# Attention pipeline: alternating PSUM tiles for the score tiles of the first iterations and the mask tiles of the last ones

A Trainium2 kernel in raw Bass, reviewed for correctness before it was run.

## The reference

~~~python
import numpy as np
import jax
import jax.numpy as jnp
def _softmax(x, axis=-1):
    return jax.nn.softmax(x, axis=axis)
def _gelu(x):
    return jax.nn.gelu(x, approximate=True)
def _silu(x):
    return jax.nn.silu(x)
def _sigmoid(x):
    return jax.nn.sigmoid(x)
def _layernorm(x, axis=-1, eps=1e-05):
    m = jnp.mean(x, axis=axis, keepdims=True)
    v = jnp.var(x, axis=axis, keepdims=True)
    return (x - m) / jnp.sqrt(v + eps)
def _scatter_add(tgt, idx, src, axis=0):
    return tgt.at[idx].add(src)
def _segment_sum(src, seg, n):
    return jax.ops.segment_sum(src, seg, n)
kernel_name = 'mk_adaln_d1_jaxref_r8_fbd7e8'
def setup_inputs(seed: int=0):
    np.random.seed(seed)
    _w = jnp.asarray
    def _L0_attn_setup():
        import jax, jax.numpy as jnp
        import numpy as np
        HIDDEN = 128
        HEADS = 16
        HEAD_DIM = HIDDEN // HEADS
        SPARSITY_RATIO = 0.5
        key = jax.random.key(seed)
        ks = jax.random.split(key, 6)
        B, S = (2, 256)
        lim = float(np.sqrt(6.0 / (HIDDEN + HIDDEN)))
        x = jax.random.normal(ks[0], (B, S, HIDDEN), dtype=jnp.float32)
        Wq = jax.random.uniform(ks[1], (HIDDEN, HIDDEN), minval=-lim, maxval=lim, dtype=jnp.float32)
        Wk = jax.random.uniform(ks[2], (HIDDEN, HIDDEN), minval=-lim, maxval=lim, dtype=jnp.float32)
        Wv = jax.random.uniform(ks[3], (HIDDEN, HIDDEN), minval=-lim, maxval=lim, dtype=jnp.float32)
        Wo = jax.random.uniform(ks[4], (HIDDEN, HIDDEN), minval=-lim, maxval=lim, dtype=jnp.float32)
        bo = jnp.zeros((HIDDEN,), dtype=jnp.float32)
        adaptive_threshold = jnp.asarray(0.1, dtype=jnp.float32)
        return {'x': x, 'Wq': Wq, 'Wk': Wk, 'Wv': Wv, 'Wo': Wo, 'bo': bo, 'adaptive_threshold': adaptive_threshold}
    _L0_attn_in = _L0_attn_setup()
    def _L0_ffn_setup():
        import jax, jax.numpy as jnp
        import numpy as np
        B, T, C, H, E = (1, 32, 128, 256, 8)
        STD = 0.02
        key = jax.random.key(seed)
        ks = jax.random.split(key, 8)
        f32 = jnp.float32
        return {'x': jax.random.normal(ks[0], (B, T, C), f32), 'up': jax.random.normal(ks[1], (E, H, C), f32) * STD, 'gate': jax.random.normal(ks[2], (E, H, C), f32) * STD, 'down': jax.random.normal(ks[3], (E, C, H), f32) * STD, 'router': jax.random.normal(ks[4], (E, C), f32) * STD, 'w_up_s': jax.random.normal(ks[5], (H, C), f32) * STD, 'w_gate_s': jax.random.normal(ks[6], (H, C), f32) * STD, 'w_down_s': jax.random.normal(ks[7], (C, H), f32) * STD}
    _L0_ffn_in = _L0_ffn_setup()
    _L0_c = _w((lambda *s: np.random.randn(*s).astype(np.float32) * 0.05)(2, 128))
    _L0_wmod = _w((lambda *s: np.random.randn(*s).astype(np.float32) * 0.05)(128, 6 * 128) * 128 ** (-0.5))
    _d = {'L0_attn_x': _L0_attn_in['x'], 'L0_attn_Wq': _L0_attn_in['Wq'], 'L0_attn_Wk': _L0_attn_in['Wk'], 'L0_attn_Wv': _L0_attn_in['Wv'], 'L0_attn_Wo': _L0_attn_in['Wo'], 'L0_attn_bo': _L0_attn_in['bo'], 'L0_attn_adaptive_threshold': _L0_attn_in['adaptive_threshold'], 'L0_ffn_up': _L0_ffn_in['up'], 'L0_ffn_gate': _L0_ffn_in['gate'], 'L0_ffn_down': _L0_ffn_in['down'], 'L0_ffn_router': _L0_ffn_in['router'], 'L0_ffn_w_up_s': _L0_ffn_in['w_up_s'], 'L0_ffn_w_gate_s': _L0_ffn_in['w_gate_s'], 'L0_ffn_w_down_s': _L0_ffn_in['w_down_s'], 'L0_c': _L0_c, 'L0_wmod': _L0_wmod}
    _x0 = _d['L0_attn_x']
    _d['L0_attn_x'] = jax.random.normal(jax.random.fold_in(jax.random.key(seed), 1), (2, 1024, 128), dtype=_x0.dtype)
    del _x0
    return _d
def reference(L0_attn_x, L0_attn_Wq, L0_attn_Wk, L0_attn_Wv, L0_attn_Wo, L0_attn_bo, L0_attn_adaptive_threshold, L0_ffn_up, L0_ffn_gate, L0_ffn_down, L0_ffn_router, L0_ffn_w_up_s, L0_ffn_w_gate_s, L0_ffn_w_down_s, L0_c, L0_wmod):
    def _L0_attn_ref(x, Wq, Wk, Wv, Wo, bo, adaptive_threshold):
        import jax, jax.numpy as jnp
        import numpy as np
        HIDDEN = 128
        HEADS = 16
        HEAD_DIM = HIDDEN // HEADS
        SPARSITY_RATIO = 0.5
        B, S, _ = x.shape
        H, D = (HEADS, HEAD_DIM)
        q = (x @ Wq.T).reshape(B, S, H, D).transpose(0, 2, 1, 3)
        k = (x @ Wk.T).reshape(B, S, H, D).transpose(0, 2, 1, 3)
        v = (x @ Wv.T).reshape(B, S, H, D).transpose(0, 2, 1, 3)
        scores = jnp.einsum('bhqd,bhkd->bhqk', q, k) / jnp.sqrt(jnp.asarray(D, x.dtype))
        k_keep = max(1, int(S * (1.0 - SPARSITY_RATIO)))
        topv = jax.lax.top_k(scores, k_keep)[0]
        kth = topv[..., -1:]
        thr = jnp.clip(adaptive_threshold, 0.0, 1.0)
        keep = (scores >= kth) & (scores >= thr)
        neg_inf = jnp.asarray(-jnp.inf, scores.dtype)
        masked = jnp.where(keep, scores, neg_inf)
        attn = jax.nn.softmax(masked, axis=-1)
        out = jnp.einsum('bhqk,bhkd->bhqd', attn, v)
        out = out.transpose(0, 2, 1, 3).reshape(B, S, H * D)
        return out @ Wo.T + bo
    def _L0_ffn_ref(x, up, gate, down, router, w_up_s, w_gate_s, w_down_s):
        import jax, jax.numpy as jnp
        import numpy as np
        B, T, C, H, E = (1, 32, 128, 256, 8)
        STD = 0.02
        b, t, c = x.shape
        x_ = x.reshape(b * t, c)
        logits = x_ @ router.T
        idx = jnp.argmax(logits, axis=-1)
        onehot = jax.nn.one_hot(idx, router.shape[0], dtype=x.dtype)
        u = jnp.einsum('bc,ehc->ebh', x_, up)
        g = jnp.einsum('bc,ehc->ebh', x_, gate)
        h = jax.nn.silu(g) * u
        ye = jnp.einsum('ebh,ech->ebc', h, down)
        y = jnp.einsum('ebc,be->bc', ye, onehot)
        ys = jax.nn.silu(x_ @ w_gate_s.T) * (x_ @ w_up_s.T) @ w_down_s.T
        return (y + ys).reshape(b, t, c)
    x = L0_attn_x
    mod = (_silu(L0_c) @ L0_wmod).reshape(L0_c.shape[0], 6, 1, -1)
    sa, ca, ga, sb, cb, gb = (mod[:, 0], mod[:, 1], mod[:, 2], mod[:, 3], mod[:, 4], mod[:, 5])
    ga = (2 * (ga >= 0) - 1) * jnp.maximum(jnp.abs(ga), 0.25)
    gb = (2 * (gb >= 0) - 1) * jnp.maximum(jnp.abs(gb), 0.25)
    h = _layernorm(x, axis=-1) * (1 + ca) + sa
    x = x + ga * _L0_attn_ref(h, L0_attn_Wq, L0_attn_Wk, L0_attn_Wv, L0_attn_Wo, L0_attn_bo, L0_attn_adaptive_threshold)
    h = _layernorm(x, axis=-1) * (1 + cb) + sb
    x = x + gb * _L0_ffn_ref(h, L0_ffn_up, L0_ffn_gate, L0_ffn_down, L0_ffn_router, L0_ffn_w_up_s, L0_ffn_w_gate_s, L0_ffn_w_down_s)
    return x
_drawn_inputs = setup_inputs
def setup_inputs(seed=0):
    import zlib
    import numpy as np
    out = dict(_drawn_inputs(seed))
    spreads = {'L0_attn_bo': (0.0, 0.324)}
    factors = {'L0_ffn_up': 8.0,
     'L0_ffn_gate': 8.0,
     'L0_ffn_down': 8.0,
     'L0_ffn_router': 8.0,
     'L0_ffn_w_up_s': 8.0,
     'L0_ffn_w_gate_s': 8.0,
     'L0_ffn_w_down_s': 8.0}
    for name, (base, spread) in spreads.items():
        noise = np.random.default_rng([zlib.crc32(name.encode()), seed]).standard_normal(out[name].shape)
        drawn = base * np.exp(spread * noise) if base else spread * noise
        out[name] = jnp.asarray(drawn.astype(out[name].dtype))
    for name, factor in factors.items():
        out[name] = (out[name] * factor).astype(out[name].dtype)
    return out
~~~

## The kernel before

This version passed the check below.

Parts that the change does not touch are left out, as marked.

~~~python
import concourse.bass as bass
from concourse import mybir
from contextlib import ExitStack
F32 = mybir.dt.float32
BF16 = mybir.dt.bfloat16
I32 = mybir.dt.int32
ACT = mybir.ActivationFunctionType
ALU = mybir.AluOpType
AX = mybir.AxisListType
P = 128
B, S, C = 2, 1024, 128
H, D = 16, 8
QT = S // P
HEADS = B * H
PAIRS = HEADS // 2
SLOTS = 2 * QT
KEEP = S // 2
E, F = 8, 256
FB = F // P
PARTS = 3
REP = PARTS * PARTS
KROWS = REP * D
AUX = 96
UROWS = AUX + PARTS
WROWS = AUX + 2 * PARTS
CAP = P // 2
VW = 32
CHUNK = 512
CT = CHUNK // P
EPS = 1e-5
NWT = 4 + 3 * (E + 1) * FB
POOL_LINKS = 35
COUNTED = [[SLOTS - 1]] + [[n - 1] for n in range(1, 7)] + [[], [6], [], [7], [8, 9], [10, 11], [12], [13], [14]]
LAG = 4
DAMP = [1.0, 1.0, 0.6, 0.9, 0.5]
SLOPE = 2.5066 / S / 4.5 / 2
SLACK = 2.0 ** -21
BISECT = 36
def prepare(nc, T, x, wq, wk, wv, wo, bo, thr, up, gate, down, router, up_s, gate_s, down_s, c_in, wmod, qk_aug):
# ... lines 40 to 54 left out
    NCH = B * S // CHUNK
    with nc.Block() as block:
# ... lines 57 to 131 left out
        def _(act):
# ... lines 133 to 137 left out
            for ch in range(NCH):
                for t in range(CT):
# ... lines 140 to 142 left out
                    if ch >= 2:
                        act.wait_ge(qtok_done, ch - 1)
                        act.wait_ge(tp_ready, 2 * (ch - 1))
                    act.activation(T.qkp[:, ch % 2, t, 0, :], T.pA[:, (g % 2) * 512:(g % 2) * 512 + 2 * C], ACT.Copy).then_inc(part1, 1)
                    act.activation(T.V[:, b * H:(b + 1) * H, tt, :],
                                   T.pA[:, (g % 2) * 512 + 2 * C:(g % 2) * 512 + 3 * C].rearrange("p (h d) -> p h d", d=D),
# ... lines 149 to 161 left out
        def _(dve):
# ... lines 163 to 207 left out
            link(dve.tensor_tensor(T.rsx[:, :], T.rsx[:, :], T.stdx[:, :], ALU.add))
            link(dve.tensor_scalar(T.rsx[:, :], T.rsx[:, :], 0.5, None, ALU.mult))
            link(dve.reciprocal(T.rsx[:, :], T.rsx[:, :]))
            normalise(0)
            for ch in range(NCH):
# ... lines 213 to 220 left out
                for t in range(CT):
                    g = ch * CT + t
                    src = T.pA[:, (g % 2) * 512:(g % 2) * 512 + 2 * C]
                    qkp = T.qkp[:, ch % 2, t, :, :]
                    dve.wait_ge(v_done, g + 1)
# ... lines 226 to 233 left out
            dve.wait_ge(wt_ready, groups + 1)
            dve.tensor_copy(T.rT[:, :], T.pA[:, 0:E]).then_inc(wt_even, 1)
        @block.tensor
        def _(pe):
# ... lines 238 to 247 left out
            def weights(k):
                dst = T.pM if k % 2 else T.pO
                for j in range(min(4, NWT - 4 * k)):
                    last = nc.tensor.transpose(dst[:, j * C:(j + 1) * C], nat[:, 4 * k + j, :], T.ident[:, :])
# ... lines 252 to 263 left out
            for ch in range(NCH):
                pe.wait_ge(ht_ready, ch + 1)
                for t in range(CT):
                    g = ch * CT + t
                    if g >= 2:
                        pe.wait_ge(qkv_used, g - 1)
                    nc.tensor.matmul(T.pA[:, (g % 2) * 512:(g % 2) * 512 + 3 * C], T.hT[:, t * P:(t + 1) * P],
                                     T.wT[:, 0:3 * C], start=True, stop=True).then_inc(qkv_ready, 1)
                if ch + 1 < NCH:
# ... lines 273 to 283 left out
            for k in range(1, groups):
                if k >= 3:
                    pe.wait_ge(*((wt_odd, (k - 1) // 2) if k % 2 else (wt_even, k // 2)))
                weights(k)
            nc.tensor.transpose(T.pA[:, 0:E], T.rt_nat[:, :], T.ident[0:E, 0:E]).then_inc(wt_ready, 1)
def attention(nc, T, qk_aug):
    sem = T.sem
# ... lines 291 to 293 left out
    s_load = sem("s_load")
    a_ready, a_copied, a_counted = sem("a_ready"), sem("a_copied"), sem("a_counted")
    u_ready, w_ready, e_ready, p_ready = sem("u_ready"), sem("w_ready"), sem("e_ready"), sem("p_ready")
    pv_done, o_copied, ot_ready, o_done, o_chain = sem("pv_done"), sem("o_copied"), sem("ot_ready"), sem("o_done"), sem("o_chain")
    v_ready, qg_ready = sem("v_ready"), sem("qg_ready")
    m_taken, m_kept, st_taken, flagged = sem("m_taken"), sem("m_kept"), sem("st_taken"), sem("flagged")
    pos_ready, pos_used, sel_ready = sem("pos_ready"), sem("pos_used"), sem("sel_ready")
    gat_ready, gat_used = sem("gat_ready"), sem("gat_used")
    ss_ready, ss_copied, step_t, step_c = sem("ss_ready"), sem("ss_copied"), sem("step_t"), sem("step_c")
    selT_ready, selT_copied = sem("selT_ready"), sem("selT_copied")
    cnt_ready, w8_ready, z_ready, kth_ready = sem("cnt_ready"), sem("w8_ready"), sem("z_ready"), sem("kth_ready")
    tp_ready, sc_ready, flag_ready, t_ready, t_final = (sem("tparts_ready"), sem("scattered"), sem("flag_ready"),
                                                        sem("t_ready"), sem("t_final"))
    rows_src, rowsT_ready, rows_copied = sem("rows_src"), sem("rowsT_ready"), sem("rows_copied")
    chain, chain_p = sem("search_chain"), sem("search_chain_pool")
    fb_ready, fb_copied, fb_chain = sem("fb_ready"), sem("fb_copied"), sem("fb_chain")
    settled = sem("settled")
    FBN = SLOTS * (2 + 5 * BISECT + 4)
    K0 = len(DAMP)
    last_i = PAIRS + 2
    def static(i):
        return isinstance(i, int)
    def iterations(eng, body):
        for i in range(3):
            body(i)
        with eng.Fori(3, PAIRS - 1) as i:
            body(i)
        for i in range(PAIRS - 1, last_i + 1):
            body(i)
    def scores(i):
        return not static(i) or i < PAIRS
    def searches(i):
        return not static(i) or 1 <= i <= PAIRS
    def b_tile(i, n):
        g = (i - 2) * SLOTS + n - LAG
        if static(i) and not 0 <= g < PAIRS * SLOTS:
            return None
        k = (n - LAG) % SLOTS
        return g, k // QT, k % QT
    def head_before(i, n):
        return 2 * (i - 2) + (n - LAG) // QT - 1
    with nc.Block() as block:
        @block.sync
        def _(sp):
            def load(dst, w, head, s):
                sp.dma_start(dst, qk_aug[w, :, bass.ds(head * D, D), :]).then_inc(s, 16)
            def aux(e):
                sp.dma_start(T.QB[AUX:WROWS, e, :], T.rowsT[e * 48:(e + 1) * 48, :]).then_inc(aux_load[e], 16)
            def load_a(i, e):
                sp.wait_ge(a_ready, i * SLOTS + (e + 1) * QT)
                load(T.QA[0:KROWS, e, :], 0, 2 * i + 2 + e, a_load[e])
                load(T.KA[0:KROWS, e, :], 1, 2 * i + 2 + e, a_load[e])
            def body(i):
                more_a = not static(i) or i < PAIRS - 1
                if b_tile(i, LAG):
                    if not (static(i) and i == 2):
                        sp.wait_ge(p_ready, (i - 2) * SLOTS)
                    load(T.QB[0:KROWS, 1, :], 0, 2 * i - 3, b_load[1])
                    load(T.KB[0:KROWS, 1, :], 1, 2 * i - 3, b_load[1])
                    aux(1)
                if more_a:
                    load_a(i, 0)
                if searches(i):
                    if b_tile(i, LAG):
                        sp.wait_ge(p_ready, (i - 2) * SLOTS + QT)
                    load(T.QB[0:KROWS, 0, :], 0, 2 * i - 2, b_load[0])
                    load(T.KB[0:KROWS, 0, :], 1, 2 * i - 2, b_load[0])
                if scores(i):
                    if searches(i):
                        sp.wait_ge(t_final, i)
                    for w, dst in ((1, T.KS), (0, T.QS)):
                        for e in range(2):
                            load(dst[0:KROWS, e, :], w, 2 * i + e, s_load)
                if searches(i):
                    sp.wait_ge(rows_copied, i)
                    aux(0)
                if more_a:
                    load_a(i, 1)
            for e in range(2):
                load(T.QA[0:KROWS, e, :], 0, e, a_load[e])
                load(T.KA[0:KROWS, e, :], 1, e, a_load[e])
            iterations(sp, body)
        @block.gpsimd
        def _(pool):
            def gate():
                pool.sem_inc(settled, 1)
            def values(e, pair):
                if not (static(pair) and pair == 0):
                    pool.wait_ge(pv_done, pair * QT - QT + (e + 1) * (QT // 2))
                gate()
# ... lines 384 to 395 left out
            def body(i):
# ... lines 397 to 401 left out
                if searches(i):
                    pool.wait_ge(a_counted, i * SLOTS)
                    gate()
                    pool.tensor_scalar(T.Fb[:, :], T.cnt[:, :], 0.0, None, ALU.is_ge).then_inc(flagged, 1)
                    pool.tensor_copy(T.st[:, :, 0], T.cnt[:, :])
                    pool.tensor_scalar(T.st[:, :, 2], T.cnt[:, :], 0.0, None, ALU.is_ge)
                    pool.wait_ge(m_taken, i)
                    gate()
# ... lines 410 to 412 left out
                    gate()
                    link(pool.tensor_scalar(T.mp0[:, :], T.gs[:, 1:2], 0.0, None, ALU.max))
                    gate()
                    pool.tensor_scalar(T.sk[:, :], T.mp0[:, :], -SLACK, None, ALU.mult)
                    pool.tensor_scalar(T.nd[:, :], T.gs[:, 0:1], 1.0, 8.0, ALU.mult, ALU.add)
                    link(pool.tensor_scalar(T.sl[:, :], T.mp0[:, :], SLOPE, None, ALU.mult))
                    link(pool.tensor_tensor(T.dt[:, :], T.nd[:, :], T.sl[:, :], ALU.mult))
                    pool.tensor_tensor(T.tc[:, 0:1], T.dt[:, :], T.thrc[:, :], ALU.add).then_inc(step_t, 1)
                    for k in range(K0):
# ... lines 422 to 429 left out
                        pool.tensor_scalar(T.tc[:, k + 1:k + 2], T.dt[:, :], T.ns[:, 0:1], T.tc[:, k:k + 1],
                                           ALU.mult, ALU.add).then_inc(step_t, 1)
                        if scores(i):
                            query(i, k)
                if b_tile(i, LAG):
                    values(1, i - 2)
                if searches(i):
# ... lines 437 to 439 left out
                    gate()
                    link(pool.tensor_scalar(T.z8[:, :], T.iota[:, 0:8], T.ix[:, 0:1], None, ALU.subtract))
                    pool.tensor_tensor(T.z8[:, :], T.z8[:, :], T.z8[:, :], ALU.mult).then_inc(z_ready, 1)
                    pool.tensor_scalar(T.bad[:, 2:3], T.bad[:, 1:2], CAP + 0.5, None, ALU.is_gt)
                    link(pool.tensor_scalar(T.nd[:, :], T.ix[:, :], -4.5, None, ALU.add))
                    link(pool.tensor_tensor(T.nd[:, :], T.nd[:, :], T.nd[:, :], ALU.mult))
                    gate()
                    link(pool.tensor_scalar(T.nd[:, :], T.nd[:, :], 9.5, None, ALU.is_gt))
                    link(pool.tensor_tensor(T.nd[:, :], T.nd[:, :], T.gs[:, 2:3], ALU.mult))
                    link(pool.tensor_tensor(T.badb[:, :], T.nd[:, :], T.bad[:, 2:3], ALU.add))
                    pool.wait_ge(kth_ready, i)
                    gate()
                    link(pool.tensor_scalar(T.kth[:, :], T.kth[:, :], 0.5, None, ALU.mult))
                    link(pool.tensor_tensor(T.kth[:, :], T.kth[:, :], T.sk[:, :], ALU.add))
                    gate()
# ... lines 455 to 481 left out
        def _(act):
# ... lines 483 to 487 left out
            def body(i):
                for n in range(SLOTS):
                    ahead = b_tile(i, n + 1)
                    if ahead:
                        g, e, t = ahead
                        act.wait_ge(w_ready, g + 1)
                        if not (static(i) and g < 4):
                            act.wait_ge(pv_done, (i - 2) * QT + (n + 1 - LAG - 4) // 2 + 1)
                        act.activation(T.E[:, (n + 1) % 4, :], T.pW[:, :], ACT.Exp).then_inc(e_ready, 1)
                    for m in COUNTED[n] if (scores(i) if n else searches(i)) else ():
                        act.wait_ge(a_copied, i * SLOTS + m + 1 if n else i * SLOTS)
                        if m == 0 and searches(i):
                            act.wait_ge(st_taken, i)
# ... lines 501 to 503 left out
                    if bt and bt[2] == 0 and not (static(i) and bt[0] < QT):
                        copy_o(head_before(i, n))
                    if not searches(i):
                        continue
                    if n in (3, 4):
                        act.wait_ge(ss_ready, 2 * (i - 1) + n - 2)
                        if n == 3 and not (static(i) and i == 1):
                            act.wait_ge(t_final, i - 1)
                        act.activation(T.Ss[:, (n - 3) * 512:(n - 2) * 512], T.pM[:, :], ACT.Copy).then_inc(ss_copied, 1)
# ... lines 513 to 525 left out
        def _(dve):
# ... lines 527 to 529 left out
            def finish_o(head):
                dve.wait_ge(ot_ready, head + 1)
                o = T.pM[:, 0:QT * (D + 1)].rearrange("p (t c d) -> p c t d", c=2, d=D + 1)
                rl = T.rl[:, :].rearrange("p (c t) -> p c t", c=2)
                if not (static(head) and head == 0):
                    dve.wait_ge(o_done, head)
                done(dve.reciprocal(rl, o[:, :, :, D]), o_chain, head + 1)
                dve.tensor_tensor(T.attn[:, bass.ds(head, 1), :, :].rearrange("p o (c t) d -> p (o c) t d", c=2), o[:, :, :, 0:D],
                                  rl.unsqueeze(3).broadcast_to([P, 2, QT // 2, D]), ALU.mult).then_inc(o_done, 1)
            def exhaustive(i):
# ... lines 540 to 543 left out
                for n in range(SLOTS):
# ... lines 545 to 548 left out
                    flink(dve.tensor_copy(T.lo[:, :], T.thrc[:, :]))
                    flink(dve.tensor_scalar(T.stp[:, :], T.Mp[:, n:n + 1], 0.0, 1.0, ALU.max, ALU.add))
                    dve.sem_inc(settled, 1)
                    with dve.Fori(0, BISECT) as r:
                        base = (i - 1) * FBN + n * (6 + 5 * BISECT) + 2 + 5 * r
                        done(dve.tensor_tensor(T.mid[:, :], T.lo[:, :], T.stp[:, :], ALU.add), fb_chain, base + 1)
                        done(dve.tensor_scalar(T.Wm[:, :], T.Ss[:, :], T.mid[:, 0:1], None, ALU.is_ge, ALU.add,
                                               accum_out=T.cf[:, :]), fb_chain, base + 2)
                        done(dve.scalar_tensor_tensor(T.mid[:, :], T.cf[:, :], KEEP - 0.5, T.stp[:, :], ALU.is_ge, ALU.mult),
                             fb_chain, base + 3)
                        done(dve.tensor_tensor(T.lo[:, :], T.lo[:, :], T.mid[:, :], ALU.add), fb_chain, base + 4)
                        done(dve.tensor_scalar(T.stp[:, :], T.stp[:, :], 0.5, None, ALU.mult), fb_chain, base + 5)
                        dve.sem_inc(settled, 1)
                    m[0] += 5 * BISECT
                    flink(dve.tensor_scalar(T.mid[:, :], T.Mp[:, n:n + 1], 0.0, -SLACK, ALU.max, ALU.mult))
                    flink(dve.tensor_tensor(T.lo[:, :], T.lo[:, :], T.mid[:, :], ALU.add))
                    flink(dve.tensor_tensor(T.Tt[:, n:n + 1], T.lo[:, :], T.thrc[:, :], ALU.max))
                    flink(dve.tensor_copy(T.cf[:, :], T.lo[:, :]))
                dve.sem_inc(settled, 1)
                assert m[0] == FBN, (m[0], FBN)
            def search(i, n, place):
                at = (n, place)
                if at == (0, 0):
                    dve.wait_ge(a_copied, i * SLOTS)
                    if not (static(i) and i == 1):
                        dve.wait_ge(m_kept, i - 1)
                    done(dve.tensor_copy(T.Mp[:, :], T.M[:, :]), m_taken, i)
                if at == (1, 1):
                    dve.wait_ge(pos_ready, i)
                    if not (static(i) and i == 1):
                        dve.wait_ge(tp_ready, i - 1)
                    dve.tensor_tensor(T.posF[:, :], T.pM[:, 0:SLOTS], T.Fb[:, :], ALU.mult).then_inc(pos_used, 1)
                if at == (1, 2):
                    dve.wait_ge(pos_used, i)
                    dve.tensor_tensor(T.Sel[:, :, :, :].rearrange("p t e c -> p e t c"),
                                      T.iota[:, 0:CAP].unsqueeze(1).unsqueeze(1).broadcast_to([P, 2, QT, CAP]),
                                      T.posF[:, :].rearrange("p (e t) -> p e t", e=2).unsqueeze(3).broadcast_to([P, 2, QT, CAP]),
                                      ALU.is_equal).then_inc(sel_ready, 1)
                    dve.tensor_reduce(T.bad[:, 1:2], T.posF[:, :], AX.X, ALU.max)
                if at == (2, 2):
                    dve.wait_ge(gat_ready, i)
                    dve.tensor_copy(T.Qc[:, :], T.pM[0:KROWS, 0:P])
                    dve.tensor_copy(T.gs[:, :], T.pM[:, P:P + 3]).then_inc(gat_used, 1)
                t = T.tc[:, K0:K0 + 1]
                if at == (10, 2):
                    dve.wait_ge(step_t, i * (K0 + 1))
                    dve.tensor_scalar(T.junk_d[:, :], T.Ss[:, :], t, None, ALU.is_ge, ALU.add, accum_out=T.c1[:, :]).then_inc(cnt_ready, 1)
                if at == (11, 1):
                    done(dve.scalar_tensor_tensor(T.Wm[:, :], T.Ss[:, :], t, T.Ss[:, :], ALU.is_lt, ALU.mult), chain, i)
                if at == (11, 2):
                    dve.max(T.W8[:, :], T.Wm[:, :]).then_inc(w8_ready, 1)
                if at == (12, 1):
                    dve.wait_ge(z_ready, i)
                    dve.wait_ge(w8_ready, i)
                    dve.scalar_tensor_tensor(T.h8[:, :], T.z8[:, :], 0.5, T.W8[:, :], ALU.is_lt, ALU.mult,
                                             accum_out=T.kth[:, :]).then_inc(kth_ready, 1)
                if at == (15, 0):
                    dve.wait_ge(sc_ready, i)
                    dve.tensor_copy(T.flag[0:1, 0:1], T.pM[0:1, 64:65])
                    done(dve.tensor_reduce(T.Tt[:, :].rearrange("p (e t) -> p t e", e=2),
                                           T.pM[:, 0:48].rearrange("p (t e a) -> p t e a", e=2, a=PARTS), AX.X, ALU.add),
                         flag_ready, i)
                if at == (15, 1):
                    dve.tensor_scalar(T.Tt[:, :], T.Tt[:, :], T.thrc[:, 0:1], None, ALU.max).then_inc(t_ready, 1)
                if at == (15, 2):
                    dve.wait_ge(t_ready, i)
                    dve.sem_inc(settled, 1)
                    flag = dve.value_load(T.flag[0:1, 0:1], min_val=0, max_val=P * 2)
                    with dve.If(flag > 0):
                        exhaustive(i)
                    with dve.Else():
                        dve.sem_inc(fb_copied, 2 * SLOTS)
                        dve.sem_inc(fb_chain, FBN)
                    dve.sem_inc(t_final, 1)
            def take_rows(i):
                dve.wait_ge(rowsT_ready, i)
                if not (static(i) and i == 1):
                    for e in range(2):
                        dve.wait_ge(aux_load[e], (i - 1) * 16)
                dve.tensor_copy(T.rowsT[:, :], T.pM_b[0:96, 0:P]).then_inc(rows_copied, 1)
            def body(i):
                for n in range(SLOTS):
                    if searches(i):
                        search(i, n, 0)
                    if scores(i):
                        g = i * SLOTS + n
                        dve.wait_ge(a_ready, g + 1)
                        if not (static(i) and g < 4):
                            dve.wait_ge(a_counted, g - 3)
                        dve.tensor_scalar(T.Sc[:, n % 4, :], T.pA[:, :], 1.0, None, ALU.mult, ALU.max,
                                          accum_out=T.M[:, n:n + 1]).then_inc(a_copied, 1)
                    bt = b_tile(i, n)
                    if searches(i):
                        search(i, n, 1)
                    if bt:
                        g, e, t = bt
                        dve.wait_ge(e_ready, g + 1)
                        dve.wait_ge(u_ready, g + 1)
                        dve.scalar_tensor_tensor(T.E[:, n % 4, :], T.pU[:, :], 0.0, T.E[:, n % 4, :],
                                                 ALU.is_ge, ALU.mult).then_inc(p_ready, 1)
                    if bt and bt[2] == 1 and not (static(i) and bt[0] < QT):
                        finish_o(head_before(i, n))
                    if n == 0 and searches(i - 1):
                        take_rows(i - 1)
                    if searches(i):
                        search(i, n, 2)
            iterations(dve, body)
            finish_o(HEADS - 1)
        @block.tensor
        def _(pe):
            def products(i, n):
                m = (n - LAG) // 2 - 1
                k, e = m % (QT // 2), (m // (QT // 2)) % 2
                pe.wait_ge(p_ready, (i - 2) * SLOTS + n - LAG)
                if k == 0:
                    head = 2 * (i - 2) + m // (QT // 2)
                    pe.wait_ge(v_ready, head + 1)
                    if not (static(i) and head == 0):
                        pe.wait_ge(o_copied, head)
                for par in range(2):
                    for c in range(2):
                        g = 32 * (2 * par + c)
                        last = nc.tensor.matmul(T.pO[g:g + VW, :], T.V32[:, e, 2 * k + par, :],
                                                T.E[:, (n - 2 + par) % 4, c * 512:(c + 1) * 512],
                                                start=(k == 0), stop=(k == QT // 2 - 1))
                last.then_inc(pv_done, 1)
            def gather_o(head):
                pe.wait_ge(o_copied, head + 1)
                if not (static(head) and head == 0):
                    pe.wait_ge(o_done, head)
                for t in range(QT // 2):
                    o = t * 2 * (D + 1)
                    last = nc.tensor.matmul(T.pM[:, o:o + 2 * (D + 1)], T.Osb[:, t * P:(t + 1) * P],
                                            T.osel[:, :, :].rearrange("p c d -> p (c d)"), start=True, stop=True)
                last.then_inc(ot_ready, 1)
            def search(i, n):
                if n == 1:
                    pe.wait_ge(flagged, i)
                    if not (static(i) and i == 1):
                        pe.wait_ge(rows_copied, i - 1)
                    F = T.Fb[:, :].rearrange("p (e t) -> p e t", e=2)
# ... lines 690 to 694 left out
                if n == 2:
# ... lines 696 to 698 left out
                    for e in range(2):
                        for t in range(QT):
                            nc.tensor.matmul(T.pM[0:KROWS, e * CAP:(e + 1) * CAP], T.QG[:, e, t, :], T.Sel[:, t, e, :],
                                             start=(t == 0), stop=(t == QT - 1))
                    for e in range(2):
# ... lines 704 to 707 left out
                if n in (3, 4):
                    if n == 3:
                        pe.wait_ge(gat_used, i)
                        pe.wait_ge(s_load, i * 64)
                    else:
                        pe.wait_ge(ss_copied, 2 * (i - 1) + 1)
                    for e in range(2):
                        last = nc.tensor.matmul(T.pM[e * CAP:(e + 1) * CAP, :], T.Qc[0:KROWS, e * CAP:(e + 1) * CAP],
                                                T.KS[0:KROWS, e, (n - 3) * 512:(n - 2) * 512], start=True, stop=True)
                    last.then_inc(ss_ready, 1)
                if n == 9:
                    pe.wait_ge(ss_copied, 2 * i)
                    if b_tile(i, 6) and not (static(i) and i == 2):
                        pe.wait_ge(o_done, 2 * (i - 2))
                    for t in range(QT):
# ... lines 723 to 727 left out
                    pe.wait_ge(selT_copied, i)
                    if b_tile(i, 13):
                        pe.wait_ge(o_done, 2 * (i - 2) + 1)
                    for t in range(QT):
                        nc.tensor.matmul(T.pM[:, t * 6:(t + 1) * 6], T.SelT[:, t * P:(t + 1) * P],
                                         T.tpm[:, :, :].rearrange("p e a -> p (e a)"), start=True, stop=True)
                    nc.tensor.matmul(T.pM[0:1, 64:65], T.badb[:, 0:1], T.ones_b[:, 0:1], start=True, stop=True).then_inc(sc_ready, 1)
                if n == 15:
                    pe.wait_ge(t_ready, i)
                    pe.sem_inc(settled, 1)
                    flag = pe.value_load(T.flag[0:1, 0:1], min_val=0, max_val=P * 2)
                    with pe.If(flag > 0):
                        if b_tile(i, 14):
                            pe.wait_ge(o_done, 2 * (i - 2) + 1)
                            pe.sem_inc(settled, 1)
                        for m in range(SLOTS):
                            for hf in range(2):
                                if m + hf:
                                    pe.wait_ge(fb_copied, (i - 1) * 2 * SLOTS + 2 * m + hf)
                                nc.tensor.matmul(T.pM[:, :], T.QS[0:KROWS, m // QT, (m % QT) * P:(m % QT + 1) * P],
                                                 T.KS[0:KROWS, m // QT, hf * 512:(hf + 1) * 512], start=True, stop=True).then_inc(fb_ready, 1)
                    with pe.Else():
                        pe.sem_inc(fb_ready, 2 * SLOTS)
            def transpose_rows(i):
                if b_tile(i, 14):
                    pe.wait_ge(o_done, 2 * (i - 2) + 1)
                pe.wait_ge(fb_copied, i * 2 * SLOTS)
                pe.wait_ge(rows_src, i)
                nc.tensor.transpose(T.pM_b[0:96, 0:P], T.RP[:, :], T.ident_b[:, :]).then_inc(rowsT_ready, 1)
            def body(i):
                for n in range(SLOTS):
                    if scores(i):
                        ga = i * SLOTS + n
                        ea, ta = n // QT, n % QT
                        if ta == 0:
                            pe.wait_ge(a_load[ea], (i + 1) * 32)
                        if not (static(i) and ga == 0):
                            pe.wait_ge(a_copied, ga)
                        for c in range(2):
                            last = nc.tensor.matmul(T.pA[:, c * 512:(c + 1) * 512], T.QA[0:KROWS, ea, ta * P:(ta + 1) * P],
                                                    T.KA[0:KROWS, ea, c * 512:(c + 1) * 512], start=True, stop=True)
                        last.then_inc(a_ready, 1)
                    ahead = b_tile(i, n + 1)
                    if ahead:
                        gb, e, t = ahead
                        if t == 0:
                            pe.wait_ge(b_load[e], (i - 1) * 32)
                            pe.wait_ge(aux_load[e], (i - 1) * 16)
                        if not (static(i) and gb == 0):
                            pe.wait_ge(e_ready, gb)
                        for c in range(2):
                            last = nc.tensor.matmul(T.pW[:, c * 512:(c + 1) * 512], T.KB[0:WROWS, e, t * P:(t + 1) * P],
                                                    T.QB[0:WROWS, e, c * 512:(c + 1) * 512], start=True, stop=True)
                        last.then_inc(w_ready, 1)
                    bt = b_tile(i, n)
                    if bt:
                        gb, e, t = bt
                        first = static(i) and gb == 0
                        if not first:
                            pe.wait_ge(p_ready, gb)
                        for c in range(2):
                            last = nc.tensor.matmul(T.pU[:, c * 512:(c + 1) * 512], T.KB[0:UROWS, e, t * P:(t + 1) * P],
                                                    T.QB[0:UROWS, e, c * 512:(c + 1) * 512], start=True, stop=True)
                        last.then_inc(u_ready, 1)
                        if n % 2 == 0 and not first:
                            products(i, n)
                        if t == 1 and not (static(i) and gb < QT):
                            if searches(i):
                                pe.wait_ge(*((ss_copied, 2 * i) if n < QT else (selT_copied, i)))
                            elif n < QT:
                                pe.wait_ge(rows_copied, PAIRS)
                            gather_o(head_before(i, n))
                    if n == 0 and searches(i - 1):
                        transpose_rows(i - 1)
                    if searches(i):
                        search(i, n)
            iterations(pe, body)
            products(last_i, LAG)
            gather_o(HEADS - 1)
def feed_forward(nc, T, out):
    sem = T.sem
    at_ready, att_ready, att_copied = sem("ff_attn"), sem("ff_attnT_ready"), sem("ff_attnT")
    pr_ready, x1_ready, var_ready, std_ready = sem("ff_proj"), sem("ff_x1"), sem("ff_var"), sem("ff_std")
    xhat_ready, xt_ready, ht_ready = sem("ff_xhat"), sem("ff_xt"), sem("ff_ht")
    lg_ready, oh_ready, ohT_ready, ohT_done = sem("ff_logits"), sem("ff_onehot"), sem("ff_ohT"), sem("ff_ohT_done")
    ohb_ready, mask_done, xe_ready, xe_used = sem("ff_ohb_ready"), sem("ff_mask_done"), sem("ff_xe"), sem("ff_xe_used")
    silu_done, h_ready, hm_ready = sem("ff_silu"), sem("ff_h"), sem("ff_hm")
    sh_ready, sh_silu, sh_h = sem("ff_shared"), sem("ff_shared_silu"), sem("ff_shared_h")
    y_ready, ys_ready, yt_ready, y_done = sem("ff_y"), sem("ff_y_scaled"), sem("ff_y_tokens"), sem("ff_y_done")
    out_done, chain, primed = sem("ff_out"), sem("ff_chain"), sem("ff_primed")
    NCH = B * S // CHUNK
    ATT, PROJ, NORM, XT, ROUTE, ONEHOT = 1, 2, 3, 5, 6, 7
    with nc.Block() as block:
        @block.sync
        def _(sp):
            for c in range(NCH):
                sp.wait_ge(y_done, c + 1)
                sp.dma_start(out[c * CHUNK:(c + 1) * CHUNK, :].rearrange("(t p) c -> p t c", p=P), T.x2[:, :, :]).then_inc(out_done, 16)
# ... lines 826 to 837 left out
        def _(act):
# ... lines 839 to 854 left out
            def mask(c, e):
                act.wait_ge(ohb_ready, c * E + e + 1)
                act.activation(T.mask[:, c % 2, e, :], T.pW[:, (e % 2) * 512:(e % 2 + 1) * 512], ACT.Copy).then_inc(mask_done, 1)
            copy_att(0)
            std(0)
# ... lines 860 to 862 left out
            for c in range(NCH):
# ... lines 864 to 873 left out
                act.wait_ge(xe_used, (c + 1) * E)
                act.activation(T.sg2[:, 0, :], T.pA[:, :], ACT.Silu).then_inc(silu_done, 1)
                for f in range(FB):
                    act.wait_ge(sh_ready, FB * c + f + 1)
                    if c:
                        act.wait_ge(sh_h, FB * (c - 1) + f + 1)
                    act.activation(T.sg2[:, 1, f * 512:(f + 1) * 512], (T.pA if f else T.pW)[:, 0:512], ACT.Silu).then_inc(sh_silu, 1)
                if c + 1 < NCH:
                    mask(c + 1, 0)
                    mask(c + 1, 1)
        @block.vector
        def _(dve):
# ... lines 886 to 892 left out
            def residual(c):
# ... lines 894 to 903 left out
                link(last)
                dve.tensor_scalar(T.veps[:, :], T.mv[:, :, 1], EPS, None, ALU.add).then_inc(var_ready, 1)
            def norm(c):
                dve.wait_ge(std_ready, c + 1)
                link(dve.reciprocal(T.rs[:, :], T.std[:, :]))
                link(dve.tensor_tensor(T.rs[:, :], T.rs[:, :], T.veps[:, :], ALU.mult))
                link(dve.tensor_tensor(T.rs[:, :], T.rs[:, :], T.std[:, :], ALU.add))
                link(dve.tensor_scalar(T.rs[:, :], T.rs[:, :], 0.5, None, ALU.mult))
                link(dve.reciprocal(T.rs[:, :], T.rs[:, :]))
                for t in range(CT):
# ... lines 914 to 950 left out
            for c in range(NCH):
# ... lines 952 to 978 left out
                dve.wait_ge(y_ready, c + 1)
                dve.tensor_scalar(T.yT[:, :], T.pO[:, :], T.mod[:, 5 * B + b:5 * B + b + 1], None, ALU.mult).then_inc(ys_ready, 1)
            finish(NCH - 1)
        @block.tensor
# ... lines 983 to 1091 left out
class Places:
    def __init__(self, nc, ctx):
        def sb(name, shape, dt):
            return ctx.enter_context(nc.sbuf_tensor(name, shape, dt))
# ... lines 1096 to 1130 left out
        ps = ctx.enter_context(nc.psum_tensor("ps", [P, 4096], F32))
# ... lines 1132 to 1134 left out
        self.sem = lambda name: ctx.enter_context(nc.semaphore(name))
def place_prepare(T, nc, ctx):
    def sb(name, shape, dt):
        return ctx.enter_context(nc.sbuf_tensor(name, shape, dt))
# ... lines 1139 to 1153 left out
def place_attention(T, nc, ctx):
    def sb(name, shape, dt):
        return ctx.enter_context(nc.sbuf_tensor(name, shape, dt))
# ... lines 1157 to 1207 left out
def place_feed_forward(T, nc, ctx):
    def sb(name, shape, dt):
        return ctx.enter_context(nc.sbuf_tensor(name, shape, dt))
# ... lines 1211 to 1226 left out
def build(nc, x, wq, wk, wv, wo, bo, thr, up, gate, down, router, up_s, gate_s, down_s, c_in, wmod, out, qk_aug):
    with ExitStack() as kept:
        T = Places(nc, kept)
# ... lines 1230 to 1239 left out
def kernel(**inputs):
# ... lines 1241 to 1247 left out
    for name in names:
        a = np.ascontiguousarray(inputs["L0_" + name])
        arrays["in_" + name] = a
        args.append(nc.dram_tensor("in_" + name, a.shape, mybir.dt.from_np(a.dtype), kind="ExternalInput").ap())
    out = nc.dram_tensor("out_0", (B, S, C), F32, kind="ExternalOutput").ap()
    qk_aug = nc.dram_tensor("qk_aug", (2, REP, HEADS * D, S), BF16).ap()
# ... lines 1254 to 1256 left out
~~~

## The change

In the first two iterations no B tiles run, so `pW` is idle; in the last three no A tiles run, so `pA` is idle. The change lends the idle PSUM region to the busy stream. A tiles alternate between `pA` and `pW` while `a_alone(i)`, and U tiles alternate between `pU` and `pA` while `b_alone(i)`. TensorE's waits on `a_copied` and `p_ready` are relaxed by one tile there, so it can fill one region while VectorE drains the other.

~~~diff
--- before.py
+++ after.py
@@ -329,8 +329,16 @@
         if static(i) and not 0 <= g < PAIRS * SLOTS:
             return None
         k = (n - LAG) % SLOTS
         return g, k // QT, k % QT
+    def a_alone(i):
+        return static(i) and i < 2
+    def b_alone(i):
+        return not scores(i)
+    def a_bank(i, n):
+        return T.pW if a_alone(i) and n % 2 else T.pA
+    def u_bank(i, n):
+        return T.pA if b_alone(i) and n % 2 else T.pU
     def head_before(i, n):
         return 2 * (i - 2) + (n - LAG) // QT - 1
     with nc.Block() as block:
         @block.sync
@@ -634,18 +642,18 @@
                         g = i * SLOTS + n
                         dve.wait_ge(a_ready, g + 1)
                         if not (static(i) and g < 4):
                             dve.wait_ge(a_counted, g - 3)
-                        dve.tensor_scalar(T.Sc[:, n % 4, :], T.pA[:, :], 1.0, None, ALU.mult, ALU.max,
+                        dve.tensor_scalar(T.Sc[:, n % 4, :], a_bank(i, n), 1.0, None, ALU.mult, ALU.max,
                                           accum_out=T.M[:, n:n + 1]).then_inc(a_copied, 1)
                     bt = b_tile(i, n)
                     if searches(i):
                         search(i, n, 1)
                     if bt:
                         g, e, t = bt
                         dve.wait_ge(e_ready, g + 1)
                         dve.wait_ge(u_ready, g + 1)
-                        dve.scalar_tensor_tensor(T.E[:, n % 4, :], T.pU[:, :], 0.0, T.E[:, n % 4, :],
+                        dve.scalar_tensor_tensor(T.E[:, n % 4, :], u_bank(i, n), 0.0, T.E[:, n % 4, :],
                                                  ALU.is_ge, ALU.mult).then_inc(p_ready, 1)
                     if bt and bt[2] == 1 and not (static(i) and bt[0] < QT):
                         finish_o(head_before(i, n))
                     if n == 0 and searches(i - 1):
@@ -760,12 +768,13 @@
                         ga = i * SLOTS + n
                         ea, ta = n // QT, n % QT
                         if ta == 0:
                             pe.wait_ge(a_load[ea], (i + 1) * 32)
-                        if not (static(i) and ga == 0):
-                            pe.wait_ge(a_copied, ga)
+                        turns = int(a_alone(i))
+                        if not (static(i) and ga <= turns):
+                            pe.wait_ge(a_copied, ga - turns)
                         for c in range(2):
-                            last = nc.tensor.matmul(T.pA[:, c * 512:(c + 1) * 512], T.QA[0:KROWS, ea, ta * P:(ta + 1) * P],
+                            last = nc.tensor.matmul(a_bank(i, n)[:, c * 512:(c + 1) * 512], T.QA[0:KROWS, ea, ta * P:(ta + 1) * P],
                                                     T.KA[0:KROWS, ea, c * 512:(c + 1) * 512], start=True, stop=True)
                         last.then_inc(a_ready, 1)
                     ahead = b_tile(i, n + 1)
                     if ahead:
@@ -783,11 +792,11 @@
                     if bt:
                         gb, e, t = bt
                         first = static(i) and gb == 0
                         if not first:
-                            pe.wait_ge(p_ready, gb)
+                            pe.wait_ge(p_ready, gb - int(b_alone(i)))
                         for c in range(2):
-                            last = nc.tensor.matmul(T.pU[:, c * 512:(c + 1) * 512], T.KB[0:UROWS, e, t * P:(t + 1) * P],
+                            last = nc.tensor.matmul(u_bank(i, n)[:, c * 512:(c + 1) * 512], T.KB[0:UROWS, e, t * P:(t + 1) * P],
                                                     T.QB[0:UROWS, e, c * 512:(c + 1) * 512], start=True, stop=True)
                         last.then_inc(u_ready, 1)
                         if n % 2 == 0 and not first:
                             products(i, n)
~~~

## The check

The check is the build for the chip, then a run in the instruction-level simulator with its race detector on. The run must end, and the outputs must be finite and agree with the reference within bounds. The ways it can end:

A. it passes
B. a data race: two accesses to the same memory (SBUF, PSUM or DRAM) that nothing orders, a PSUM bank conflict among them
C. a semaphore race: a wait that different increments can meet, or an increment or clear that is not ordered with a wait and can change what the wait sees
D. deadlock or hang: instructions wait on each other for ever, whether the build finds the cycle, the simulator stops, or the run times out
E. NaN or inf turns up in an output or on the way
F. wrong values: finite, but they differ from the reference by more than the check allows
G. a read of memory that was never written or still holds another tile's data, or an access out of bounds
H. the build refuses the kernel: no space, an operand or instruction that the hardware rules do not allow, or a check of the builder such as low-precision accumulation
I. the chip stops the program with an error

## The review, before the run

Numbers used: PAIRS = 16, SLOTS = 16, LAG = 4, last_i = 18. Iterations 0–2 are static, 3–14 run in `Fori`, and 15–18 are static. `a_alone` holds for i = 0, 1 and `b_alone` for i = 16, 17, 18.

**A stream, i = 0 and 1.** Tile ga writes `pA` for even n and `pW` for odd n. SLOTS is even, so the parity carries over from i = 0 to i = 1. `pe.wait_ge(a_copied, ga - turns)` waits for ga - 1, which means tile ga - 2, the last user of that region, has been read. Tiles 0 and 1 need no wait.

**A stream, leaving the double phase.** At ga = 32 `turns` is 0, so TensorE waits for a_copied >= 32. That covers `pA` (tile 30) and `pW` (tile 31). The first W tile is `b_tile(2, 4)`, issued at n = 3, after that wait. ScalarE reads `pW` only where `ahead` exists, never in i < 2. Safe.

**Other users of the A stream.** The `Sc` ring is still guarded by `a_counted, g - 3`. `T.M` is written and copied by VectorE alone. `load_a` waits on `a_ready`, which still means TensorE has finished reading `QA`/`KA`. Safe.

**U stream into `pA`.** The first such tile is (16, 1), gb = 221, waiting for p_ready >= 220. VectorE drains A tile 255 from `pA` earlier in its queue than the multiply that raises p_ready to 220. Safe.

**U stream inside the double phase.** From (16, 2) on, gb and gb - 2 share a region, and p_ready >= gb - 1 covers the read of gb - 2. At (17, 0), gb = 236 goes to `pU`; tile 235 was in `pA` and tile 234 in `pU`; the wait is 235. Safe. i = 18 has only n = 0..3.

**U stream, entering the double phase.** This place deserves the least trust.
- At (16, 0), gb = 14·16 + 0 - 4 = 220. `u_bank(16, 0)` is `T.pU` because n is even.
- The previous tile, (15, 15), gb = 219, has `b_alone(15)` false, so it is also in `T.pU`.
- The same region is used twice running, yet `pe.wait_ge(p_ready, gb - int(b_alone(i)))` asks only for 219, which is met when tile 218 is done. The read of tile 219 is what raises p_ready to 220.

Other edges that might order the two:
- TensorE's wait before W tile 221 is e_ready >= 221, the Exp of tile 220. That Exp waits for w_ready >= 221 and pv_done >= 13·8 + 4 + 1 = 109. Product 109 needs only p_ready >= 218.
- `pe.wait_ge(t_ready, i)` at n = 15 is met by `search(i, 15, 1)`, which VectorE issues before its multiply of tile 219.
- The `If` branch would wait on `fb_copied`, which comes after that multiply, but only when the fallback flag is set. The usual `Else` branch waits on nothing.
- `products(16, 0)` waits for p_ready >= 220, and `transpose_rows(15)` waits on `fb_copied`, but both are issued after the U matmuls.

So the `start=True` matmuls of tile 220 can write `pU` while VectorE's `scalar_tensor_tensor` for tile 219 reads it. After t_ready, TensorE has a flag load, a branch and one W tile before it gets there. VectorE has a 1024-column PSUM read, about 1 µs, so real overlap is likely. The Trainium skill's "PSUM — Partial Sum Buffer" page says a TensorE write and a VectorE read in one bank and quadrant collide, and that the reader mostly gets wrong data. The entry needs the full gb for its first tile, or a parity that starts in `pA`.

**Semaphores and deadlock.** Increment counts are unchanged and every changed wait is weaker, so no cycle appears. `a_copied` and `p_ready` each have one incrementing engine.

**Shapes, memory and numerics.** `a_bank`/`u_bank` pass two-bank [128, 1024] views; each matmul still targets one 512-column bank. No allocation or arithmetic changes.

Chances: A 4%, B 88%, C 2%, D 1%, E 0.5%, F 3%, G 0.5%, H 1%, I 0%.

Forecast: B

## The result

The version failed with a data race.

~~~text
PsumBankConflict: PSUM bank conflict (core 0): PE WRITE(ps) and the earlier DVE READ(ps) both use PSUM bank 2, partitions 0-31, and nothing orders them: the earlier instruction is DVE instruction #871 and engine PE is only synchronized with DVE instructions through #870. Two engines may not access one 2048-byte PSUM bank within the same 32-partition quadrant at the same time, reads included and whether or not their bytes overlap (here partitions 0-127 on DVE and 0-127 on PE): the bank is one single-ported RAM per partition and the hardware does not arbitrate. On trn2 the NEFF runs to completion and NRT reports TRAINIUM_NC_ERROR_TYPE_PSUM_COLLISION (NRT_EXEC_COMPLETED_WITH_ERR, code 1004), a colliding read can return corrupted data and a colliding Activation or DVE write is mostly dropped; measured for every pairing of a PE write, an Activation read or write and a DVE read or write in one block, clean across quadrants and across banks. Order the two with a semaphore wait, or put them on different banks. (neuron-cc's scheduler fences such pairs, in a pass concourse does not run; Tile serializes the accesses to each PSUM bank.)
Prior Instruction I-5831 : DVE TensorScalarPtr wait:S[u_ready]>=220 out=[dt.float32@E_set+3072:[[4096, 128], [1, 1024]]] in=[dt.float32@ps_set+1024:[[4096, 128], [1, 1024]], 0, dt.float32@E_set+3072:[[4096, 128], [1, 1024]]] op0=AluOpType.is_ge reverse0=False op1=AluOpType.mult reverse1=False apply_transpose=False is_tensor_scalar_addr=False is_scalar_tensor_tensor=True is_tensor_tensor_scan=False negate_second_output=False  update:S[p_ready]++1
Current Instruction I-9054 :  PE Matmult wait:S[p_ready]>=219 out=[dt.float32@ps_set+1024:[[4096, 128], [1, 512]]] in=[dt.bfloat16@QB_set+1024:[[2048, 99], [1, 512]], dt.bfloat16@KB_set+1536:[[2048, 99], [1, 128]]] start_tensor_calc=True stop_tensor_calc=True tile_size=(128, 128) tile_position=(0, 0) 
~~~

## The repair

A later version passed the same check. Against the failing version:

~~~diff
--- before.py
+++ after.py
@@ -786,20 +786,23 @@
                             pe.wait_ge(e_ready, gb)
                         for c in range(2):
                             last = nc.tensor.matmul(T.pW[:, c * 512:(c + 1) * 512], T.KB[0:WROWS, e, t * P:(t + 1) * P],
                                                     T.QB[0:WROWS, e, c * 512:(c + 1) * 512], start=True, stop=True)
                         last.then_inc(w_ready, 1)
                     bt = b_tile(i, n)
                     if bt:
                         gb, e, t = bt
                         first = static(i) and gb == 0
+                        if b_alone(i) and i == PAIRS and n == 1:
+                            pe.wait_ge(a_copied, PAIRS * SLOTS)
+                        turns = int(b_alone(i) and not (i == PAIRS and n == 0))
                         if not first:
-                            pe.wait_ge(p_ready, gb - int(b_alone(i)))
+                            pe.wait_ge(p_ready, gb - turns)
                         for c in range(2):
                             last = nc.tensor.matmul(u_bank(i, n)[:, c * 512:(c + 1) * 512], T.KB[0:UROWS, e, t * P:(t + 1) * P],
                                                     T.QB[0:UROWS, e, c * 512:(c + 1) * 512], start=True, stop=True)
                         last.then_inc(u_ready, 1)
                         if n % 2 == 0 and not first:
                             products(i, n)
                         if t == 1 and not (static(i) and gb < QT):
                             if searches(i):
                                 pe.wait_ge(*((ss_copied, 2 * i) if n < QT else (selT_copied, i)))
~~~

## Why

**The lines.** Two lines together cause the fault. `return T.pA if b_alone(i) and n % 2 else T.pU` picks the region for a U tile. `pe.wait_ge(p_ready, gb - int(b_alone(i)))` relaxes TensorE's wait by one tile whenever `b_alone(i)` holds. The relaxed wait is enough by itself only if tile gb - 1 used the other region.

**The arithmetic.** PAIRS = 16 and SLOTS = 16, so `b_alone` first holds at i = 16.
- At (16, 0), gb = 14·16 + 0 - 4 = 220. Here n is even, so tile 220 goes to `pU`.
- The tile before it, 219, belongs to (15, 15). `b_alone(15)` is false, so it is also in `pU`.
- TensorE waits for p_ready >= 219, which VectorE's multiply for tile 218 meets. Only the multiply for tile 219 raises p_ready to 220, and that multiply is the read that must finish first.

**The message agrees.** The prior instruction waits for `u_ready` >= 220, which is g + 1 for g = 219. Its E operand is at `E_set+3072`, slot 3, which is n % 4 for n = 15. It reads `ps_set+1024`, which is bank 2 at 512 columns a bank. The current instruction waits for `p_ready` >= 219 and writes the same start. Its `QB_set+1024` and `KB_set+1536` give e = 1, c = 0 and t = 4, which `b_tile(16, 0)` returns for tile 220.

**Other edges.** The checker says PE is synchronised with DVE through #870, and the read is #871. The wait on `t_ready` at n = 15 fits this: `search(i, n, 1)` issues that increment just before the multiply of tile 219. The later `products(16, 0)` does wait for p_ready >= 220, but it follows the U matmuls in code order.

**The repair.** The line `turns = int(b_alone(i) and not (i == PAIRS and n == 0))`, with `pe.wait_ge(p_ready, gb - turns)`, removes the fault. At (16, 0) `turns` is 0, so TensorE waits for 220, which the reader of tile 219 signals itself. This is a cure, not a way to quiet the checker: the wait names the completion of the conflicting read. From (16, 1) on the two regions alternate. Tile 221 goes to `pA`, and tile 222 goes to `pU` after p_ready >= 221, which covers the read of tile 220.

The other added line, `pe.wait_ge(a_copied, PAIRS * SLOTS)` at (16, 1), has nothing to do with the reported conflict. It protects `pA`, whose last A tile, 255, VectorE drains at (15, 15) before the multiply of tile 219. The existing wait for p_ready >= 220 already covers that drain through VectorE's order. The message points the same way: at tile 220's matmul PE was already synchronised with everything in DVE before #871, and by code order the drain is among that. The line states the dependence openly, but by this reading the order does not need it. The repair without it was not run.

The A-stream half of the change needed no repair. Its entry is sound because no A tile comes before tile 0 and tiles 0 and 1 start in different regions, and its exit because tile 32 waits for the full a_copied >= 32.

**Not settled.** The message shows missing order; it does not show how far the two accesses overlapped in time. It names one conflict, and the version that passed carries both added lines, so the runs do not separate them.

## On a chip

It can do harm on a chip whenever the two accesses overlap: the page "PSUM — Partial Sum Buffer" of the Trainium skill says that a TensorE write and a VectorE read in one bank and quadrant are not arbitrated, that the run ends with status 1004, and that the reader mostly gets wrong data. By the code, a `start=True` matmul that lands early can also replace the tile 219 mask before VectorE reads it. How often the timing would bring the two together is not shown.

## The review in hindsight

The review forecast B and named the place: (16, 0), tile 220 in `pU` behind tile 219 in `pU`, with a wait for 219. The tool reports the same wait values and the same region.

The deciding step was to treat the boundary between i = 15 and i = 16 as a case of its own and ask which region the previous tile had used: "The same region is used twice running". It then looked for every other edge that might order the two. It placed `t_ready` before the multiply and `products(16, 0)` after the matmuls, which agrees with PE being synchronised through #870 only.

Its statement that VectorE drains A tile 255 earlier in its queue also holds, and shows that the repair's extra `a_copied` wait is redundant by code order.

One small gap: it offered "a parity that starts in `pA`" without working it out. With p_ready >= 219 alone, the drain of A tile 255 would not be covered. By code order the `t_ready` wait at n = 15 would cover it (not run).

## What to carry to other kernels

When a single buffer becomes two for part of a loop and the wait is relaxed by one, check the first trip of the new phase separately: the last trip of the old phase may have used the region that the new phase starts in. Write down region and tile number for the trips on both sides of each boundary, and require the wait to reach the count raised by that region's last reader. Then list every other semaphore edge between the two engines and place it before or after the access in code order. An edge one instruction too early does not help.
